# A change to a kernel

A Trainium2 kernel in raw Bass. Each change is traced through the code before it is run; then its result is given, and at the end why.

## The inputs

The reference program's inputs, by name, type and shape:

~~~text
L0_attn_x: float32 [4, 256, 256]
L0_attn_Wq: float32 [256, 2048]
L0_attn_Wk: float32 [256, 512]
L0_attn_Wv: float32 [256, 512]
L0_attn_Wo: float32 [2048, 256]
L0_ffn_gate_w: float32 [16, 256]
L0_ffn_sgate_w: float32 [1, 256]
L0_ffn_w13: float32 [16, 352, 256]
L0_ffn_w2: float32 [16, 256, 176]
L0_ffn_shared_gate_up_w: float32 [1408, 256]
L0_ffn_shared_down_w: float32 [256, 704]
L0_c: float32 [4, 256]
L0_wmod: float32 [256, 1536]
~~~

## The kernel

This version passes the check below. Parts that the changes do not touch are left out, as marked.

~~~python
from contextlib import ExitStack
import concourse.bass as bass
from concourse import mybir
F32 = mybir.dt.float32
F32R = mybir.dt.float32r
BF16 = mybir.dt.bfloat16
ACT = mybir.ActivationFunctionType
ALU = mybir.AluOpType
AX_X = mybir.AxisListType.X
P = 128
BATCH, SEQ, HID = 4, 256, 256
KC = HID // P
NT = SEQ // P
HEADS, KV, HD = 16, 4, 128
UNITS = HEADS // 2
EXPERTS, INNER, SHARED, TOP_K = 16, 176, 704, 4
CHUNKS = -(-(EXPERTS * INNER + SHARED) // P)
GATES = EXPERTS + 1
GW = 32
EPS = 1e-5
MASKED = -3.0e38
SENTINEL = -5.0
HALF = BATCH * SEQ // 2
RAW = 4
FFN_RING = 4
EARLY = 4
SPLITS = 10
LOOKAHEAD = 3
def build(nc, x_d, wq_d, wk_d, wv_d, wo_d, gate_d, up_d, down_d, c_d, wmod_d,
          cos_d, sin_d, ident_d, causal_d, select_d, out_d):
    with ExitStack() as ctx:
        def sb(name, shape, dt):
            return ctx.enter_context(nc.sbuf_tensor(name, shape, dt))
        def sem(name):
            return ctx.enter_context(nc.semaphore(name))
# ... lines 36 to 74 left out
        gate_sign = sb("gate_sign", [P, BATCH, 2, KC], F32)
        ones = sb("ones", [P, P], F32)
        stats = sb("stats", [P, BATCH + 1, NT, 6], F32)
        mv = sb("mv", [P, BATCH + 1, NT, 2], F32)
# ... lines 79 to 91 left out
        left20 = sb("left20", [P, NT, EXPERTS + 4], F32)
        coef = sb("coef", [P, NT, GATES], F32)
        rest = sb("rest", [P, 2, NT, GATES], F32)
        piece = sb("piece", [P, 2, NT, GATES], BF16)
        pieces = sb("pieces", [P, NT, 3, GW], F32)
        flat = wq[:, 0, :, :].rearrange("p c n -> p (c n)")
        flat2 = wq[:, 1, :, :].rearrange("p c n -> p (c n)")
# ... lines 99 to 106 left out
        bank = [ctx.enter_context(nc.psum_tensor(f"bank{i}", [P, 512], F32)) for i in range(8)]
# ... lines 108 to 135 left out
        d_ok, y_read, x1_ok = (sem(n) for n in ("d_ok", "y_read", "x1_ok"))
        lt_ok, lt_out, l_ok, rmax_ok, rexp_ok, r_step, piece_step, pieces_ok, cT_ok, coefs_ok = (sem(n) for n in (
            "lt_ok", "lt_out", "l_ok", "rmax_ok", "rexp_ok", "r_step", "piece_step", "pieces_ok", "cT_ok", "coefs_ok"))
        w_in = [sem(f"w_in{i}") for i in range(FFN_RING)]
        w_hi, w_lo = (sem(n) for n in ("w_hi", "w_lo"))
# ... lines 141 to 149 left out
        def piece_of(w, w_v, cols):
            return w_v[:, :, cols], w[:, :, :, cols], KC
        q4 = [piece_of(wq, wq_v, slice(g * 512, (g + 1) * 512)) for g in range(KV)]
        all_k = slice(0, KV * HD)
        o4 = [(wo_v[:, 4 * r:4 * r + 4, :], wo[:, :, 4 * r:4 * r + 4, :], 4) for r in range(4)]
        splits = [piece_of(wk, wk_v, all_k), q4[0], q4[1], piece_of(wv, wv_v, all_k), q4[2], o4[0], q4[3], o4[1], o4[2], o4[3]]
        K_SPLIT, V_SPLIT = 0, 3
        Q_SPLIT = [1, 2, 4, 6]
        O_SPLIT = [5, 7, 8, 9]
        BY_POOL = (1, 5, 9)
        def wait_split(engine, i):
            engine.wait_ge(hi_split, i + 1)
            if i in BY_POOL:
                engine.wait_ge(pool_lo, len([j for j in BY_POOL if j <= i]))
            else:
                engine.wait_ge(dve_lo, i + 1 - len([j for j in BY_POOL if j <= i]))
        def raw_piece(i):
            return raw[:, i % RAW, :].rearrange("p (c n) -> p c n", c=splits[i][2])
        def norm1(b):
            return 0 if isinstance(b, int) and b == 0 else 2 * b - 1
        def norm2(b):
            return 2 * BATCH - 1 if isinstance(b, int) and b == BATCH - 1 else 2 * b + 2
        def s_ring(s, half):
            return s % 2 if isinstance(s, int) else half
        def stats1(b):
            return 0 if isinstance(b, int) and b == 0 else 1
        def stats2(b):
            return 2 + b
        OF_NORM2 = slice(BATCH, BATCH + 1)
        ROUTING_STEPS, PIECES_STEPS = 6, 5
        PASSES = ((1, 0), (0, 1), (0, 0))
# ... lines 181 to 202 left out
            def load_chunk(c, slot):
                sp.dma_start(raw[:, slot, 0:512], up_d[bass.ds(c, 1), :, :].rearrange("a p n -> p (a n)")).then_inc(w_in[slot], 16)
                sp.dma_start(raw[:, slot, 512:768], down_d[bass.ds(c, 1), :, :].rearrange("a p n -> p (a n)")).then_inc(w_in[slot], 16)
# ... lines 206 to 220 left out
        def _(pe):
            def norm_transposes(l):
                pe.wait_ge(z_ok, l + 1)
                zT = misc[:, :].rearrange("p (c n) -> p c n", c=KC)
                for c in range(KC):
                    for t in range(NT):
                        last = nc.tensor.transpose(zT[:, c, t * P:(t + 1) * P], z[:, t, c * P:(c + 1) * P], ident[:, :])
                last.then_inc(zT_ok, 1)
# ... lines 229 to 241 left out
            def project_k(b, g):
                n = 0
                for c in range(KC):
                    for ws, xsel in PASSES:
                        mm = nc.tensor.matmul(misc[:, 0:SEQ], wk[:, ws, c, g * HD:(g + 1) * HD],
                                              hT[:, xsel, c, bass.ds(b * SEQ, SEQ)], start=(n == 0), stop=(n == 3 * KC - 1))
                        n += 1
                mm.then_inc(k_ok, 1)
            def project_v(b, t):
                at_start = isinstance(b, int) and b == 0
                if t == 0 and not at_start:
                    pe.wait_ge(h_stat_ok, b)
                n = 0
                for c in range(KC):
                    for hs, ws in PASSES:
                        h = hT if at_start else h_stat
                        mm = nc.tensor.matmul(misc[:, :], h[:, hs, c, t * P:(t + 1) * P], wv[:, ws, c, :],
                                              start=(n == 0), stop=(n == 3 * KC - 1))
                        n += 1
                mm.then_inc(v_ok, 1)
# ... lines 262 to 279 left out
            def prob_transposes(b, p):
                u, r = UNITS * b + p, p % 2
                pe.wait_ge(norm_ok, u + 1)
                if not (isinstance(b, int) and b == 0 and p == 0):
                    pe.wait_ge(pT_lo, u)
                for j in range(2):
                    for n, dst in enumerate((p0_ps[:, j, 0:P], p0_ps[:, j, P:SEQ], p1_ps[:, j, :])):
                        at = (3 * j + n) * P
                        tr = nc.tensor.transpose(dst, prob[:, r, at:at + P], ident[:, :])
                tr.then_inc(pT_ok, 1)
# ... lines 290 to 321 left out
            def router_logits(b):
                pe.wait_ge(h_lo, norm2(b) + 1)
                n = 0
                for c in range(KC):
                    for ws, xsel in PASSES:
                        mm = nc.tensor.matmul(misc[0:GW, 0:SEQ], gw[:, ws, c, :], hT[:, xsel, c, bass.ds(b * SEQ, SEQ)],
                                              start=(n == 0), stop=(n == 3 * KC - 1))
                        n += 1
                mm.then_inc(lt_ok, 1)
            def logit_transposes(b):
                pe.wait_ge(lt_out, b + 1)
                for t in range(NT):
                    tr = nc.tensor.transpose(misc[:, t * P:(t + 1) * P], lt[:, t * P:(t + 1) * P], ident[:, :])
                tr.then_inc(l_ok, 1)
            def coef_transposes(b):
                pe.wait_ge(pieces_ok, b + 1)
                for t in range(NT):
                    tr = nc.tensor.transpose(misc[0:3 * GW, t * P:(t + 1) * P], pieces[:, t].rearrange("p a n -> p (a n)"), ident[:, :])
                tr.then_inc(cT_ok, 1)
            def gate_or_up(s, c, slot, half, i):
# ... lines 342 to 356 left out
            def coef_rows(s, c, half):
                if not (isinstance(s, int) and s == 0):
                    pe.wait_ge(scaled_ok, s)
                nc.tensor.matmul(c_ps[:, :], select[:, bass.ds(c * P, P)], coefT[:, half * HALF:(half + 1) * HALF],
                                 start=True, stop=True).then_inc(c_ok, 1)
            def down(s, slot, half, opening=False):
                pe.wait_ge(a_lo, s + 1)
                for t in range(4):
                    for n, (as_, ws) in enumerate(PASSES):
                        mm = nc.tensor.matmul(y2_ps[2 * half + t // 2][:, t % 2, :], actT[:, s_ring(s, half), as_, t * P:(t + 1) * P],
                                              w_dn[:, slot, ws, :], start=(opening and t % 2 == 0 and n == 0), stop=False, skip_group_check=True)
                mm.then_inc(down_ok, 1)
            def step(s, c, slot, half):
                gate_or_up(s, c, slot, half, 0)
                gate_or_up(s, c, slot, half, 1)
                coef_rows(s, c, half)
            def modulation(part, fields):
                for j, field in enumerate(fields):
                    for ko in range(KC):
                        at = (field - 2 * part) * HID + ko * P
                        for c in range(KC):
                            mm = nc.tensor.matmul(mod_ps[part][:, j, ko, :], wmod[part][:, c, at:at + P], ce[:, 2, c, :],
                                                  start=(c == 0), stop=(c == KC - 1))
                mm.then_inc(mod_cols, 1)
            def gate_rows(b):
                pe.wait_ge(diag_ok, b + 1)
                nc.tensor.matmul(misc[:, :], ones[:, :], ybuf[:, :, :].rearrange("p t n -> p (t n)"), start=True, stop=True).then_inc(mod_rows, 1)
            pe.wait_ge(in_mod, 16)
            pe.wait_ge(c_step, 4)
# ... lines 386 to 401 left out
            def batch(b, first, last):
                for p in range(UNITS):
# ... lines 404 to 440 left out
                    ahead = p + LOOKAHEAD
                    if ahead < UNITS or not last:
                        if first and ahead < UNITS and ahead % 2 == 0:
                            wait_split(pe, Q_SPLIT[ahead // 2])
# ... lines 445 to 530 left out
            def chunk_pair(i):
                for slot in range(2):
                    for half in range(2):
                        at = 2 * slot + half
                        step(4 * i + at, 2 * i + slot, slot, half)
                        if at > 0:
                            down(4 * i + at - 1, (at - 1) // 2, (at - 1) % 2)
                        else:
                            down(4 * i - 1, 1, 1)
# ... lines 540 to 550 left out
        def _(act):
            nc.scalar.preload_act_table(ACT.Exp)
            def h_split(l, b):
                act.wait_ge(h_ok, l + 1)
                nc.scalar.activation(hT[:, 0, :, bass.ds(b * SEQ, SEQ)], hbuf[:, :, :], ACT.Copy).then_inc(h_hi, 1)
            def h_copy(b):
                for s in range(2):
                    i = nc.scalar.activation(h_stat[:, s], hT[:, s, :, bass.ds(b * SEQ, SEQ)], ACT.Copy)
                i.then_inc(h_stat_ok, 1)
            def split_hi(i):
                act.wait_ge(raw_in[i % RAW], 16 * (i // RAW + 1))
                nc.scalar.activation(splits[i][1][:, 0], raw_piece(i), ACT.Copy).then_inc(hi_split, 1)
            def rotate_q(b, p):
                u, r = UNITS * b + p, p % 2
                act.wait_ge(q_ok, u + 1)
                if not (isinstance(b, int) and b == 0 and p < 2):
                    act.wait_ge(q_lo, u - 1)
                nc.scalar.activation(rot[0:64, r], q_ps[64:128, :, :], ACT.Copy)
                nc.scalar.activation(rot[64:128, r], q_ps[0:64, :, :], ACT.Copy).then_inc(q_rot, 1)
            def rotate_k(b, g):
                n = KV * b + g
                act.wait_ge(k_ok, n + 1)
                if not (isinstance(b, int) and b == 0 and g == 0):
                    act.wait_ge(k_lo, n)
                nc.scalar.activation(krot[0:64, :], misc[64:128, 0:SEQ], ACT.Copy)
                nc.scalar.activation(krot[64:128, :], misc[0:64, 0:SEQ], ACT.Copy).then_inc(k_rot, 1)
# ... lines 577 to 589 left out
            def pT_split(b, p):
                u = UNITS * b + p
                act.wait_ge(pT_ok, u + 1)
                if not (isinstance(b, int) and b == 0 and p == 0):
                    act.wait_ge(o_ok, u)
                nc.scalar.activation(pT[:, 0, 0:2 * SEQ], bank[4][:, :], ACT.Copy).then_inc(pT_hi, 1)
                nc.scalar.activation(pT[:, 0, 2 * SEQ:], bank[5][:, 0:2 * P], ACT.Copy).then_inc(pT_hi, 1)
            def o_split(b, p):
                u = UNITS * b + p
                act.wait_ge(o_ok, u + 1)
                if not (isinstance(b, int) and b == 0 and p == 0):
                    act.wait_ge(d_ok, u)
                nc.scalar.activation(oT[:, 0], o_ps[:, :, :], ACT.Copy).then_inc(o_hi, 1)
            def v_split(b, t):
                act.wait_ge(v_ok, NT * b + t + 1)
                if t == 0 and not (isinstance(b, int) and b == 0):
                    act.wait_ge(o_ok, UNITS * b)
                nc.scalar.activation(v[:, 0, t, :], misc[:, :], ACT.Copy).then_inc(v_hi, 1)
            def router_exps(b):
                act.wait_ge(rmax_ok, b + 1)
                lg = misc[:, 0:NT * P].rearrange("p (t n) -> p t n", t=NT)
                for t in range(NT):
                    nc.scalar.activation(rexp[:, t, :], lg[:, t, 0:EXPERTS], ACT.Exp, bias=rmax[:, t:t + 1], accum_out=rtot[:, 0, t:t + 1])
                nc.scalar.activation(sg[:, 0], lg[:, :, EXPERTS:GATES], ACT.Exp, scale=-1.0).then_inc(rexp_ok, 1)
            def rows_copy(b):
                act.wait_ge(mod_rows, b + 1)
                nc.scalar.activation(gates[:, b].rearrange("p j n -> p (j n)"), misc[:, :], ACT.Copy).then_inc(rows_out, 1)
# ... lines 617 to 629 left out
            def batch(b, first, last):
                for p in range(UNITS):
                    if p == 0:
                        v_split(b, 0)
                    if not first and p == 3:
                        h_split(norm2(b - 1), b - 1)
                    if not first and not last and p == 5:
                        router_exps(b - 1)
                    if last and p == UNITS - 1:
                        nc.scalar.preload_act_table(ACT.Silu)
                        silu_of(0, 0)
                    pT_split(b, p)
                    if last and p == 5:
                        router_exps(b - 1)
                    if first and p in (2, 6):
                        rows_copy({2: 0, 6: 2}[p])
                    if not last and p == 4:
                        h_split(norm1(b + 1), b + 1)
                    if p < UNITS - 1:
                        exps(b, p + 1)
                    elif not last:
                        exps(b + 1, 0)
                    if p == 0:
                        v_split(b, 1)
                    ahead = p + LOOKAHEAD
                    if ahead < UNITS or not last:
                        ab, ap = (b, ahead) if ahead < UNITS else (b + 1, ahead - UNITS)
                        if ap % 2 == 0:
                            rotate_k(ab, ap // 2)
                        rotate_q(ab, ap)
                    if last and p == UNITS - 1:
                        break
                    if first and p == 0:
                        split_hi(4)
                    if first and p == 1:
                        split_hi(6)
                    if first and p in (0, 1, 3, 4):
                        split_hi({0: 5, 1: 7, 3: 8, 4: 9}[p])
                    if not last and p == 6:
                        h_copy(b + 1)
                    if last and p in (4, 5):
                        for slot in range(2 * p - 8, 2 * p - 6):
                            weights_hi(0, slot, True)
                    o_split(b, p)
                    if first and p in (4, 6):
                        rows_copy({4: 1, 6: 3}[p])
            def weights_hi(i, slot, first):
                if first:
                    act.wait_ge(w_in[slot], 32)
                    act.wait_ge(q_ok, UNITS * BATCH)
                else:
                    act.wait_ge(w_in[slot], 32 * i)
                    act.wait_ge(down_ok, 4 * i - 2 + 2 * slot)
                nc.scalar.activation(gu_at[slot][:, 0:512], raw[:, slot, 0:512], ACT.Copy)
                nc.scalar.activation(w_dn[:, slot, 0], raw[:, slot, 512:768], ACT.Copy).then_inc(w_hi, 1)
            def silu_of(s, half):
                act.wait_ge(g_ok, s + 1)
                if not (isinstance(s, int) and s < 2):
                    act.wait_ge(prod_ok, s - 1)
                nc.scalar.activation(silu[s_ring(s, half)], g_ps[:, :], ACT.Silu).then_inc(silu_ok, 1)
            def act_hi(s, half):
                act.wait_ge(scaled_ok, s + 1)
                if not (isinstance(s, int) and s < 2):
                    act.wait_ge(down_ok, s - 1)
                nc.scalar.activation(actT[:, s_ring(s, half), 0, :], scaled[s_ring(s, half)], ACT.Copy).then_inc(a_hi, 1)
# ... lines 695 to 716 left out
            def chunk_pair(i, last):
                for slot in range(2):
                    for half in range(2):
                        at = 2 * slot + half
                        silu_of(4 * i + at, half)
                        act_hi(4 * i + at, half)
                        if at == 2 and not last:
                            weights_hi(i + 1, 0, False)
                        if at == 0:
                            weights_hi(i, 1, False)
# ... lines 727 to 730 left out
        def _(dve):
            def norm_stats(n, at, rows):
                for k, x in enumerate(rows):
                    for t in range(NT):
                        i = nc.vector.bn_stats(stats[:, at.start + k, t, :], x[:, t, :])
                i.then_inc(ln_step, 1)
                dve.wait_ge(ln_step, 3 * n + 1)
                nc.vector.memset(ve[:, at], EPS)
                for k in range(len(rows)):
                    for t in range(NT):
                        i = nc.vector.bn_aggr(mv[:, at.start + k, t, :], stats[:, at.start + k, t, :])
                i.then_inc(ln_step, 1)
                dve.wait_ge(ln_step, 3 * n + 2)
                nc.vector.tensor_tensor(ve[:, at], mv[:, at, :, 1], ve[:, at], ALU.add).then_inc(ln_step, 1)
            def x_of(b):
                return xs[:, bass.ds(b, 1)].rearrange("p a t n -> p (a t) n")
            def normalize(l, n, at, b):
                dve.wait_ge(rstd_ok, n + 1)
                if not (isinstance(l, int) and l == 0):
                    dve.wait_ge(zT_ok, l)
                for t in range(NT):
                    i = nc.vector.tensor_scalar(z[:, t, :], x_of(b)[:, t, :], mv[:, bass.ds(at, 1), t, 0],
                                                rstd[:, bass.ds(at, 1), t], ALU.subtract, ALU.mult)
                i.then_inc(z_ok, 1)
            def modulate(l, b, shift):
                dve.wait_ge(zT_ok, l + 1)
                if not (isinstance(l, int) and l == 0):
                    dve.wait_ge(h_lo, l)
                zT = misc[:, :].rearrange("p (c n) -> p c n", c=KC)
                for c in range(KC):
                    i = nc.vector.tensor_scalar(hbuf[:, c, :], zT[:, c, :], modc[:, shift + 1, c, bass.ds(b, 1)],
                                                modc[:, shift, c, bass.ds(b, 1)], ALU.mult, ALU.add)
                i.then_inc(h_ok, 1)
            def h_rest(l, b):
                dve.wait_ge(h_hi, l + 1)
                at = bass.ds(b * SEQ, SEQ)
                nc.vector.tensor_tensor(hT[:, 1, :, at], hbuf[:, :, :], hT[:, 0, :, at].bitcast(F32), ALU.subtract).then_inc(h_lo, 1)
            def split_lo(i):
                dve.wait_ge(hi_split, i + 1)
                nc.vector.tensor_tensor(splits[i][1][:, 1], raw_piece(i), splits[i][1][:, 0].bitcast(F32), ALU.subtract).then_inc(dve_lo, 1)
            def q_times_cos(b, p):
                u, r = UNITS * b + p, p % 2
                dve.wait_ge(q_rot, u + 1)
                if not (isinstance(b, int) and b == 0 and p < 2):
                    dve.wait_ge(q_add, u - 1)
                nc.vector.tensor_tensor(qcos[:, r], q_ps[:, :, :], cosT[:, :].unsqueeze(1).to_broadcast([P, 2, SEQ]), ALU.mult).then_inc(q_cos, 1)
            def k_times_cos(b, g):
                n = KV * b + g
                dve.wait_ge(k_rot, n + 1)
                if not (isinstance(b, int) and b == 0 and g == 0):
                    dve.wait_ge(k_lo, n)
                nc.vector.tensor_tensor(kcos, misc[:, 0:SEQ], cosT[:, :], ALU.mult).then_inc(k_cos, 1)
            def q_split(b, p):
                u, r = UNITS * b + p, p % 2
                dve.wait_ge(q_add, u + 1)
                if not (isinstance(b, int) and b == 0 and p < 2):
                    dve.wait_ge(s_ok, u - 1)
                nc.vector.tensor_copy(qT[:, r, 0], rot[:, r]).then_inc(q_hi, 1)
                dve.wait_ge(q_hi, u + 1)
                nc.vector.tensor_tensor(qT[:, r, 1], rot[:, r], qT[:, r, 0].bitcast(F32), ALU.subtract).then_inc(q_lo, 1)
            def k_split(b, g):
                n, r = KV * b + g, g % 2
                dve.wait_ge(k_add, n + 1)
                if not (isinstance(b, int) and b == 0 and g < 2):
                    dve.wait_ge(s_ok, 2 * n - 2)
                nc.vector.tensor_copy(kT[:, r, 0, :], krot).then_inc(k_hi, 1)
                dve.wait_ge(k_hi, n + 1)
                nc.vector.tensor_tensor(kT[:, r, 1, :], krot, kT[:, r, 0, :].bitcast(F32), ALU.subtract).then_inc(k_lo, 1)
            def maxima(b, p):
                u, r = UNITS * b + p, p % 2
                dve.wait_ge(s_ok, u + 1)
                if not (isinstance(b, int) and b == 0 and p < 2):
                    dve.wait_ge(exp_ok, u - 1)
                nc.vector.tensor_reduce(nmax[:, r, 0, :], s0_ps[:, :, :], AX_X, ALU.max, negate=True)
                nc.vector.tensor_reduce(nmax[:, r, 1, :], s1_ps[:, :, :], AX_X, ALU.max, negate=True).then_inc(max_ok, 1)
            def reciprocals(b, p):
                u, r = UNITS * b + p, p % 2
                dve.wait_ge(exp_ok, u + 1)
                if not (isinstance(b, int) and b == 0 and p < 2):
                    dve.wait_ge(norm_ok, u - 1)
                nc.vector.reciprocal(rsum[:, r, :, 0:1], sums[:, r, :, 0:1])
                nc.vector.reciprocal(rsum[:, r, :, 1:3], sums[:, r, :, 1:2].to_broadcast([P, 2, 2])).then_inc(rsum_ok, 1)
            def pT_rest(b, p):
                u = UNITS * b + p
                for n, (lo, hi, bk) in enumerate(((0, 2 * SEQ, 4), (2 * SEQ, 2 * SEQ + 2 * P, 5))):
                    dve.wait_ge(pT_hi, 2 * u + n + 1)
                    i = nc.vector.tensor_tensor(pT[:, 1, lo:hi], bank[bk][:, 0:hi - lo], pT[:, 0, lo:hi].bitcast(F32), ALU.subtract)
                i.then_inc(pT_lo, 1)
            def o_rest(b, p):
                u = UNITS * b + p
                dve.wait_ge(o_hi, u + 1)
                nc.vector.tensor_tensor(oT[:, 1], o_ps[:, :, :], oT[:, 0].bitcast(F32), ALU.subtract).then_inc(o_lo, 1)
            def v_rest(b, t):
                dve.wait_ge(v_hi, NT * b + t + 1)
                nc.vector.tensor_tensor(v[:, 1, t, :], misc[:, :], v[:, 0, t, :].bitcast(F32), ALU.subtract).then_inc(v_lo, 1)
            def clamp_gates():
                dve.wait_ge(mod_cols, 2)
                for j in range(2):
                    nc.vector.tensor_scalar(modc[:, 2 + j], mod_ps[1][:, j], float(j), None, ALU.add)
                nc.vector.tensor_copy(gate_cols[:, :, :, :], mod_ps[1][:, 2:4].rearrange("p j k b -> p b j k")).then_inc(cols_out, 1)
                g, sign = gate_cols[:, :, :, :], gate_sign[:, :, :, :]
                dve.wait_ge(cols_out, 2)
                nc.vector.tensor_scalar(sign, g, 0.0, 2.0, ALU.is_ge, ALU.mult).then_inc(gates_step, 1)
                dve.wait_ge(gates_step, 1)
                nc.vector.tensor_scalar(sign, sign, -1.0, None, ALU.add).then_inc(gates_step, 1)
                dve.wait_ge(gates_step, 2)
                nc.vector.tensor_tensor(g, g, sign, ALU.mult).then_inc(gates_step, 1)
                dve.wait_ge(gates_step, 3)
                nc.vector.scalar_tensor_tensor(g, g, 0.25, sign, ALU.max, ALU.mult).then_inc(gates_step, 1)
            def gate_y(b):
                dve.wait_ge(d_ok, UNITS * (b + 1))
                if not (isinstance(b, int) and b == 0):
                    dve.wait_ge(x1_ok, b)
                ga = gates[:, bass.ds(b, 1), 0, :].to_broadcast([P, NT, HID])
                nc.vector.tensor_tensor(ybuf[:, :, :], y_ps[:, :, :], ga, ALU.mult).then_inc(y_read, 1)
            def logits_out(b):
                dve.wait_ge(lt_ok, b + 1)
                if not (isinstance(b, int) and b == 0):
                    dve.wait_ge(l_ok, b)
                nc.vector.tensor_copy(lt[0:GW, :], misc[0:GW, 0:SEQ]).then_inc(lt_out, 1)
            def router_max(b):
                dve.wait_ge(l_ok, b + 1)
                lg = misc[:, 0:NT * P].rearrange("p (t n) -> p t n", t=NT)
                nc.vector.tensor_reduce(rmax[:, :], lg[:, :, 0:EXPERTS], AX_X, ALU.max, negate=True).then_inc(rmax_ok, 1)
            def routing(b):
                count = [0]
                def after_it(i):
                    i.then_inc(r_step, 1)
                    count[0] += 1
                    dve.wait_ge(r_step, ROUTING_STEPS * b + count[0])
                dve.wait_ge(rexp_ok, b + 1)
                after_it(nc.vector.reciprocal(rtot[:, 1, :], rtot[:, 0, :]))
                for t in range(NT):
                    i = nc.vector.tensor_scalar(probs20[:, t, 0:EXPERTS], rexp[:, t, :], rtot[:, 1, t:t + 1], None, ALU.mult)
                after_it(i)
                nc.vector.tensor_scalar(sg[:, 1], sg[:, 0], 1.0, None, ALU.add)
                for t in range(NT):
                    i = nc.vector.max(top8[:, t, :], probs20[:, t, 0:EXPERTS])
                after_it(i)
                after_it(nc.vector.memset(top8[:, :, TOP_K:8], SENTINEL))
                if not (isinstance(b, int) and b == 0):
                    dve.wait_ge(pieces_ok, b)
                nc.vector.reciprocal(coef[:, :, EXPERTS:GATES], sg[:, 1])
                for t in range(NT):
                    i = nc.vector.match_replace(left20[:, t, :], top8[:, t, :], probs20[:, t, :], -1.0)
                after_it(i)
                after_it(nc.vector.scalar_tensor_tensor(coef[:, :, 0:EXPERTS], left20[:, :, 0:EXPERTS], 0.0, probs20[:, :, 0:EXPERTS],
                                                        ALU.is_lt, ALU.mult))
            def coefs_out(b):
                dve.wait_ge(cT_ok, b + 1)
                nc.vector.tensor_copy(coefT[:, bass.ds(b * SEQ, SEQ)], misc[0:3 * GW, 0:SEQ]).then_inc(coefs_ok, 1)
            def product(s, half):
                r = s_ring(s, half)
                dve.wait_ge(silu_ok, s + 1)
                dve.wait_ge(u_ok, s + 1)
                if not (isinstance(s, int) and s < 2):
                    dve.wait_ge(scaled_ok, s - 1)
                nc.vector.tensor_tensor(prod[r], u_ps[:, :], silu[r], ALU.mult).then_inc(prod_ok, 1)
            def scale(s, half):
                r = s_ring(s, half)
                dve.wait_ge(prod_ok, s + 1)
                dve.wait_ge(c_ok, s + 1)
                if not (isinstance(s, int) and s < 2):
                    dve.wait_ge(a_lo, s - 1)
                nc.vector.tensor_tensor(scaled[r], c_ps[:, :], prod[r], ALU.mult).then_inc(scaled_ok, 1)
            def act_rest(s, half):
                r = s_ring(s, half)
                dve.wait_ge(a_hi, s + 1)
                nc.vector.tensor_tensor(actT[:, r, 1, :], scaled[r], actT[:, r, 0, :].bitcast(F32), ALU.subtract).then_inc(a_lo, 1)
            nc.vector.memset(ones[:, :], 1.0)
            nc.vector.memset(pieces[:, :, :, :], 0.0)
            nc.vector.memset(lt[:, :], 0.0)
            nc.vector.memset(probs20[:, :, EXPERTS:EXPERTS + 4], SENTINEL).then_inc(coefs_ok, 1)
            dve.wait_ge(c_step, 1)
            nc.vector.tensor_scalar(ce[:, 1], ce[:, 0], 1.0, None, ALU.add).then_inc(c_step, 1)
            dve.wait_ge(c_step, 2)
            nc.vector.reciprocal(ce[:, 0], ce[:, 1]).then_inc(c_step, 1)
            dve.wait_ge(c_step, 3)
            nc.vector.tensor_tensor(ce[:, 2], ce[:, 0], cT[:, :, :], ALU.mult).then_inc(c_step, 1)
            dve.wait_ge(in_x, 16)
            norm_stats(0, slice(0, 1), [x_of(0)])
            normalize(0, 0, 0, 0)
            split_lo(0)
            dve.wait_ge(mod_cols, 1)
            for j in range(2):
                i = nc.vector.tensor_scalar(modc[:, j], mod_ps[0][:, j], float(j), None, ALU.add)
            i.then_inc(cols_out, 1)
            dve.wait_ge(cols_out, 1)
            modulate(0, 0, 0)
            h_rest(0, 0)
            dve.wait_ge(in_ident, 16)
            nc.vector.tensor_copy(ident_bf[:, :], ident[:, :]).then_inc(consts, 2)
            dve.wait_ge(in_x_rest, 16)
            norm_stats(1, slice(1, BATCH), [x_of(n) for n in range(1, BATCH)])
            split_lo(2)
            dve.wait_ge(in_rope, 32)
            k_times_cos(0, 0)
            q_times_cos(0, 0)
            k_split(0, 0)
            split_lo(3)
            q_split(0, 0)
            q_times_cos(0, 1)
            maxima(0, 0)
            k_times_cos(0, 1)
            q_split(0, 1)
            reciprocals(0, 0)
            k_split(0, 1)
            q_times_cos(0, 2)
            def batch(b, first, last):
                for p in range(UNITS):
                    if p > 0:
                        o_rest(b, p - 1)
                    elif not first:
                        o_rest(b - 1, UNITS - 1)
                    if not first and p == 3:
                        h_rest(norm2(b - 1), b - 1)
                    if not first and p == 5:
                        logits_out(b - 1)
                    if p < UNITS - 1:
                        maxima(b, p + 1)
                    elif not last:
                        maxima(b + 1, 0)
                    if p == 0:
                        v_rest(b, 0)
                    if not first and p == 5:
                        router_max(b - 1)
                    if last and p == UNITS - 1:
                        product(0, 0)
                    pT_rest(b, p)
                    if not first and p == 6:
                        routing(b - 1)
                        if not last:
                            reciprocals(b, p + 1)
                    if not first and p == 7:
                        coefs_out(b - 1)
                    if not first and p == 2:
                        normalize(norm2(b - 1), stats2(b - 1), BATCH, b - 1)
                    if not last and p == 3:
                        normalize(norm1(b + 1), 1, b + 1, b + 1)
                    if not last and p == 4:
                        modulate(norm1(b + 1), b + 1, 0)
                    ahead = p + LOOKAHEAD - 1
                    if ahead < UNITS or not last:
                        ab, ap = (b, ahead) if ahead < UNITS else (b + 1, ahead - UNITS)
                        if ap % 2 == 0 and not (first and p == 0):
                            k_split(ab, ap // 2)
                        q_split(ab, ap)
                    if not last and p == 4:
                        h_rest(norm1(b + 1), b + 1)
                    if last and p == UNITS - 1:
                        scale(0, 0)
                        break
                    if p < UNITS - 1:
                        if first or last or p != 6:
                            reciprocals(b, p + 1)
                    else:
                        reciprocals(b + 1, 0)
                    if p == 0:
                        v_rest(b, 1)
                    ahead = p + LOOKAHEAD
                    if ahead < UNITS or not last:
                        ab, ap = (b, ahead) if ahead < UNITS else (b + 1, ahead - UNITS)
                        if ap % 2 == 0:
                            k_times_cos(ab, ap // 2)
                        q_times_cos(ab, ap)
                    if first and p < 4:
                        split_lo((4, 6, 7, 8)[p])
                    if first and p == 0:
                        clamp_gates()
                    if first and p == 1:
                        dve.wait_ge(in_gw, 16)
                        nc.vector.tensor_copy(gw[:, 0], gw_raw[:, :, :]).then_inc(gw_split, 1)
                        dve.wait_ge(gw_split, 1)
                        nc.vector.tensor_tensor(gw[:, 1], gw_raw[:, :, :], gw[:, 0].bitcast(F32), ALU.subtract)
                    if not first and p == 0:
                        gate_y(b - 1)
                    if not first and p == 1:
                        dve.wait_ge(x1_ok, b)
                        norm_stats(stats2(b - 1), OF_NORM2, [x_of(b - 1)])
                    if not first and p == 2:
                        modulate(norm2(b - 1), b - 1, 2)
            batch(0, True, False)
            with dve.Fori(1, BATCH - 1) as b:
                batch(b, False, False)
            batch(BATCH - 1, False, True)
            def product(s, half):
                r = s_ring(s, half)
                dve.wait_ge(silu_ok, s + 1)
                dve.wait_ge(u_ok, s + 1)
                if not (isinstance(s, int) and s < 2):
                    dve.wait_ge(scaled_ok, s - 1)
                nc.vector.tensor_tensor(prod[r], u_ps[:, :], silu[r], ALU.mult).then_inc(prod_ok, 1)
            def scale(s, half):
                r = s_ring(s, half)
                dve.wait_ge(prod_ok, s + 1)
                dve.wait_ge(c_ok, s + 1)
                if not (isinstance(s, int) and s < 2):
                    dve.wait_ge(a_lo, s - 1)
                nc.vector.tensor_tensor(scaled[r], c_ps[:, :], prod[r], ALU.mult).then_inc(scaled_ok, 1)
            def act_rest(s, half):
                r = s_ring(s, half)
                dve.wait_ge(a_hi, s + 1)
                nc.vector.tensor_tensor(actT[:, r, 1, :], scaled[r], actT[:, r, 0, :].bitcast(F32), ALU.subtract).then_inc(a_lo, 1)
            b = BATCH - 1
            act_rest(0, 0)
            o_rest(b, UNITS - 1)
            product(1, 0)
            gate_y(b)
            scale(1, 0)
            dve.wait_ge(x1_ok, BATCH)
            norm_stats(stats2(b), OF_NORM2, [x_of(b)])
            act_rest(1, 0)
            normalize(norm2(b), stats2(b), BATCH, b)
            modulate(norm2(b), b, 2)
            h_rest(norm2(b), b)
            product(2, 0)
            scale(2, 0)
            logits_out(b)
            act_rest(2, 0)
            router_max(b)
            product(3, 0)
            scale(3, 0)
            act_rest(3, 0)
            routing(b)
            product(4, 1)
            coefs_out(b)
            scale(4, 1)
            act_rest(4, 1)
            for s in range(EARLY + 1, 2 * EARLY):
                product(s, 1)
                scale(s, 1)
                act_rest(s, 1)
            with dve.Fori(FFN_RING // 2, CHUNKS // 2) as i:
                for at in range(4):
                    product(4 * i + at, at % 2)
                    scale(4 * i + at, at % 2)
                    act_rest(4 * i + at, at % 2)
            for b in range(BATCH):
                dve.wait_ge(down_ok, 2 * CHUNKS - 1 + b // 2)
                nc.vector.tensor_tensor(z[:, :, :] if b % 2 else ybuf[:, :, :], y2_ps[b],
                                        gates[:, b, 1, :].unsqueeze(1).to_broadcast([P, NT, HID]), ALU.mult).then_inc(yg_ok, 1)
                dve.wait_ge(yg_ok, b + 1)
                nc.vector.tensor_tensor(xs[:, b], z[:, :, :] if b % 2 else ybuf[:, :, :], xs[:, b], ALU.add).then_inc(x2_ok, 1)
        @block.gpsimd
        def _(pool):
            def power(n, at):
                pool.wait_ge(ln_step, 3 * n + 3)
                if not (isinstance(n, int) and n <= stats2(0)):
                    pool.wait_ge(z_ok, norm2(n - 3) + 1)
                nc.gpsimd.tensor_tensor(rstd[:, at], ve[:, at], neg_half[:, at], ALU.pow).then_inc(rstd_ok, 1)
            def split_lo(i):
                pool.wait_ge(hi_split, i + 1)
                nc.gpsimd.tensor_tensor(splits[i][1][:, 1], raw_piece(i), splits[i][1][:, 0].bitcast(F32), ALU.subtract).then_inc(pool_lo, 1)
            def q_rope(b, p):
                u, r = UNITS * b + p, p % 2
                pool.wait_ge(q_rot, u + 1)
                nc.gpsimd.tensor_tensor(rot[:, r], rot[:, r], sinT[:, :].unsqueeze(1).to_broadcast([P, 2, SEQ]), ALU.mult).then_inc(q_sin, 1)
                pool.wait_ge(q_sin, u + 1)
                pool.wait_ge(q_cos, u + 1)
                nc.gpsimd.tensor_tensor(rot[:, r], rot[:, r], qcos[:, r], ALU.add).then_inc(q_add, 1)
            def k_rope(b, g):
                n = KV * b + g
                pool.wait_ge(k_rot, n + 1)
                nc.gpsimd.tensor_tensor(krot, krot, sinT[:, :], ALU.mult).then_inc(k_sin, 1)
                pool.wait_ge(k_sin, n + 1)
                pool.wait_ge(k_cos, n + 1)
                nc.gpsimd.tensor_tensor(krot, krot, kcos, ALU.add).then_inc(k_add, 1)
            def norm_probs(b, p):
                u, r = UNITS * b + p, p % 2
                pool.wait_ge(rsum_ok, u + 1)
                e = prob[:, r, :].rearrange("p (k n) -> p k n", k=6)
                by = rsum[:, r].rearrange("p h k -> p (h k)").unsqueeze(2).to_broadcast([P, 6, P])
                nc.gpsimd.tensor_tensor(e, e, by, ALU.mult).then_inc(norm_ok, 1)
            def add_x(b):
                pool.wait_ge(y_read, b + 1)
                at = xs[:, bass.ds(b, 1)].rearrange("p a t n -> p (a t) n")
                nc.gpsimd.tensor_tensor(at, at, ybuf[:, :, :], ALU.add).then_inc(x1_ok, 1)
            def gate_diagonals(b):
                if b == 0:
                    pool.wait_ge(gates_step, 4)
                else:
                    pool.wait_ge(mod_rows, b)
                nc.gpsimd.tensor_tensor(ybuf[:, :, :].rearrange("p t (c n) -> p (t c) n", c=KC), ident[:, :].unsqueeze(1).to_broadcast([P, 2 * KC, P]),
                                        gate_cols[:, b].rearrange("p j k -> p (j k)").unsqueeze(2).to_broadcast([P, 2 * KC, P]), ALU.mult).then_inc(diag_ok, 1)
            def coef_pieces(b):
                count = [0]
                def after_it(i):
                    i.then_inc(piece_step, 1)
                    count[0] += 1
                    pool.wait_ge(piece_step, PIECES_STEPS * b + count[0])
                pool.wait_ge(r_step, ROUTING_STEPS * (b + 1))
                after_it(nc.gpsimd.tensor_copy(piece[:, 0], coef[:, :, :]))
                if not (isinstance(b, int) and b == 0):
                    pool.wait_ge(cT_ok, b)
                nc.gpsimd.tensor_copy(pieces[:, :, 0, 0:GATES], piece[:, 0])
                after_it(nc.gpsimd.tensor_tensor(rest[:, 0], coef[:, :, :], piece[:, 0], ALU.subtract))
                after_it(nc.gpsimd.tensor_copy(piece[:, 1], rest[:, 0]))
                nc.gpsimd.tensor_copy(pieces[:, :, 1, 0:GATES], piece[:, 1])
                after_it(nc.gpsimd.tensor_tensor(rest[:, 1], rest[:, 0], piece[:, 1], ALU.subtract))
                after_it(nc.gpsimd.tensor_copy(piece[:, 0], rest[:, 1]))
                nc.gpsimd.tensor_copy(pieces[:, :, 2, 0:GATES], piece[:, 0]).then_inc(pieces_ok, 1)
            nc.gpsimd.memset(neg_half[:, :, :], -0.5).then_inc(half_ok, 1)
            pool.wait_ge(half_ok, 1)
            power(0, slice(0, 1))
            split_lo(1)
            pool.wait_ge(in_rope, 32)
            k_rope(0, 0)
            q_rope(0, 0)
            power(1, slice(1, BATCH))
            q_rope(0, 1)
            k_rope(0, 1)
            norm_probs(0, 0)
            q_rope(0, 2)
            def batch(b, first, last):
                for p in range(UNITS):
                    if not first and p == 1:
                        add_x(b - 1)
                    if first and p == 5:
                        split_lo(9)
                    if first and p in (1, 3, 5, 6):
                        gate_diagonals({1: 0, 3: 1, 5: 2, 6: 3}[p])
                    if p < UNITS - 1:
                        norm_probs(b, p + 1)
                    elif not last:
                        norm_probs(b + 1, 0)
                    if not first and p == 6:
                        coef_pieces(b - 1)
                    ahead = p + LOOKAHEAD
                    if ahead < UNITS or not last:
                        ab, ap = (b, ahead) if ahead < UNITS else (b + 1, ahead - UNITS)
                        if ap % 2 == 0:
                            k_rope(ab, ap // 2)
                        if not first and p == 1:
                            power(stats2(b - 1), OF_NORM2)
                        q_rope(ab, ap)
                    if last and p >= UNITS - EARLY:
                        weights_lo(0, p - UNITS + EARLY, True)
                    if first and p == 0:
                        split_lo(5)
            def weights_lo(i, slot, first):
                pool.wait_ge(w_hi, 2 * i + slot + 1)
                nc.gpsimd.tensor_tensor(gu_at[slot][:, 512:1024], raw[:, slot, 0:512], gu_at[slot][:, 0:512].bitcast(F32), ALU.subtract)
                nc.gpsimd.tensor_tensor(w_dn[:, slot, 1], raw[:, slot, 512:768], w_dn[:, slot, 0].bitcast(F32), ALU.subtract).then_inc(w_lo, 1)
            batch(0, True, False)
            with pool.Fori(1, BATCH - 1) as b:
                batch(b, False, False)
            batch(BATCH - 1, False, True)
            add_x(BATCH - 1)
            power(stats2(BATCH - 1), OF_NORM2)
            coef_pieces(BATCH - 1)
            with pool.Fori(FFN_RING // 2, CHUNKS // 2) as i:
                for slot in range(2):
                    weights_lo(i, slot, False)
def _constants(np):
    f = np.float32
    inv = f(1.0) / np.power(f(10000.0), np.arange(0, HD, 2, dtype=f) / f(HD)).astype(f)
    ang = np.arange(SEQ, dtype=f)[None, :] * inv[:, None]
    root = f(HD ** -0.25)
    cos = np.concatenate([np.cos(ang), np.cos(ang)]) * root
    sin = np.concatenate([-np.sin(ang), np.sin(ang)]) * root
    causal = np.tile(np.where(np.arange(P)[None, :] > np.arange(P)[:, None], f(MASKED), f(0)), (1, 2))
    select = np.zeros((3 * GW, CHUNKS * P), f)
    for n in range(EXPERTS * INNER + SHARED):
        e = min(n // INNER, EXPERTS)
        select[[e, GW + e, 2 * GW + e], n] = 1
    return cos.astype(f), sin.astype(f), np.eye(P, dtype=f), causal.astype(f), select
def kernel(**inputs):
    import numpy as np
    import ml_dtypes
    import concourse.bacc as bacc
    from concourse.bass_utils import run_bass_kernel_spmd
    i = {k[3:]: np.asarray(a) for k, a in inputs.items()}
    pad = CHUNKS * P - EXPERTS * INNER - SHARED
    def features(w, shared):
        rows = [w.reshape(EXPERTS * INNER, HID), shared, np.zeros((pad, HID), w.dtype)]
        return np.concatenate(rows).reshape(CHUNKS, P, HID)
    def as_stationary(w):
        return w.reshape(CHUNKS, P, KC, P).transpose(0, 3, 2, 1)
    gate = features(i["ffn_w13"][:, :INNER], i["ffn_shared_gate_up_w"][:SHARED])
    up = features(i["ffn_w13"][:, INNER:], i["ffn_shared_gate_up_w"][SHARED:])
    gate_up = np.stack([as_stationary(gate), as_stationary(up)], 3).reshape(CHUNKS, P, 2 * KC * P)
    down = features(i["ffn_w2"].transpose(0, 2, 1), i["ffn_shared_down_w"].T)
    router = np.zeros((HID, GW), np.float32)
    router[:, :EXPERTS] = i["ffn_gate_w"].T
    router[:, EXPERTS] = i["ffn_sgate_w"][0]
    c = i["c"].T.reshape(KC, P, BATCH).transpose(1, 0, 2).reshape(P, KC * BATCH)
    cos, sin, ident, causal, select = _constants(np)
    arrays = {
        "x_dram": i["attn_x"], "wq_dram": i["attn_Wq"], "wk_dram": i["attn_Wk"], "wv_dram": i["attn_Wv"],
        "wo_dram": i["attn_Wo"], "router_dram": router, "gate_up_dram": gate_up, "down_dram": down,
        "c_dram": c, "wmod_dram": i["wmod"], "cos_dram": cos, "sin_dram": sin, "ident_dram": ident,
        "causal_dram": causal.astype(ml_dtypes.bfloat16), "select_dram": select.astype(ml_dtypes.bfloat16),
    }
    arrays = {k: np.ascontiguousarray(a) for k, a in arrays.items()}
    nc = bacc.Bacc("TRN2", target_bir_lowering=False, num_devices=1)
    args = [nc.dram_tensor(k, a.shape, mybir.dt.from_np(a.dtype), kind="ExternalInput").ap() for k, a in arrays.items()]
    out = nc.dram_tensor("out_dram", (BATCH, SEQ, HID), F32, kind="ExternalOutput").ap()
    build(nc, *args, out)
    r = run_bass_kernel_spmd(nc, [arrays], core_ids=[0])
    return r.results[0]["out_dram"]
~~~

## The check

Each version is built for the chip and then run in the instruction-level simulator with its race detector on. The run must end, and the outputs must be finite and agree with the reference within bounds. A version can fail by a data race, a semaphore race, a deadlock, NaN or inf, wrong values, a read of memory that it has not written, or a refusal by the build. The simulator fills memory that was never written with NaN and refuses most reads of bytes that still belong to an earlier tile. The race detector takes semaphore waits and drains, with what follows from them, as order. Queue order serves between TensorE's matmuls and transposes, except in the row-tile case below; on another engine it does not order a compute instruction's write after an earlier compute instruction's read, whatever the distance. It also counts as data races, when nothing orders them, two engines on one PSUM bank and 32-partition quadrant, reads included; two matmuls from different row tiles of one tiling mode into one bank and quadrant; and two Pool instructions in which different Q7 cores both read or both write the same 16 partitions, the cores being counted from each operand's start partition. A wait on an engine's compute instruction covers its earlier compute instructions. Most reads of SBUF or PSUM bytes last written under another tensor's name are refused, padding included.

## Change 1, to the kernel above

~~~diff
--- before.py
+++ after.py
@@ -957,10 +957,6 @@
                     if last and p == UNITS - 1:
                         product(0, 0)
                     pT_rest(b, p)
-                    if not first and p == 6:
-                        routing(b - 1)
-                        if not last:
-                            reciprocals(b, p + 1)
                     if not first and p == 7:
                         coefs_out(b - 1)
                     if not first and p == 2:
@@ -981,8 +977,7 @@
                         scale(0, 0)
                         break
                     if p < UNITS - 1:
-                        if first or last or p != 6:
-                            reciprocals(b, p + 1)
+                        reciprocals(b, p + 1)
                     else:
                         reciprocals(b + 1, 0)
                     if p == 0:
@@ -1009,6 +1004,8 @@
                         norm_stats(stats2(b - 1), OF_NORM2, [x_of(b - 1)])
                     if not first and p == 2:
                         modulate(norm2(b - 1), b - 1, 2)
+                    if not first and p == 6:
+                        routing(b - 1)
             batch(0, True, False)
             with dve.Fori(1, BATCH - 1) as b:
                 batch(b, False, False)
@@ -1118,17 +1115,20 @@
                     i.then_inc(piece_step, 1)
                     count[0] += 1
                     pool.wait_ge(piece_step, PIECES_STEPS * b + count[0])
+                def same(out, x):
+                    one = ones[:, 0:NT * GATES].rearrange("p (t n) -> p t n", t=NT)
+                    return nc.gpsimd.tensor_tensor(out, x, one, ALU.mult)
                 pool.wait_ge(r_step, ROUTING_STEPS * (b + 1))
-                after_it(nc.gpsimd.tensor_copy(piece[:, 0], coef[:, :, :]))
+                after_it(same(piece[:, 0], coef[:, :, :]))
                 if not (isinstance(b, int) and b == 0):
                     pool.wait_ge(cT_ok, b)
-                nc.gpsimd.tensor_copy(pieces[:, :, 0, 0:GATES], piece[:, 0])
+                same(pieces[:, :, 0, 0:GATES], piece[:, 0])
                 after_it(nc.gpsimd.tensor_tensor(rest[:, 0], coef[:, :, :], piece[:, 0], ALU.subtract))
-                after_it(nc.gpsimd.tensor_copy(piece[:, 1], rest[:, 0]))
-                nc.gpsimd.tensor_copy(pieces[:, :, 1, 0:GATES], piece[:, 1])
+                after_it(same(piece[:, 1], rest[:, 0]))
+                same(pieces[:, :, 1, 0:GATES], piece[:, 1])
                 after_it(nc.gpsimd.tensor_tensor(rest[:, 1], rest[:, 0], piece[:, 1], ALU.subtract))
-                after_it(nc.gpsimd.tensor_copy(piece[:, 0], rest[:, 1]))
-                nc.gpsimd.tensor_copy(pieces[:, :, 2, 0:GATES], piece[:, 0]).then_inc(pieces_ok, 1)
+                after_it(same(piece[:, 0], rest[:, 1]))
+                same(pieces[:, :, 2, 0:GATES], piece[:, 0]).then_inc(pieces_ok, 1)
             nc.gpsimd.memset(neg_half[:, :, :], -0.5).then_inc(half_ok, 1)
             pool.wait_ge(half_ok, 1)
             power(0, slice(0, 1))
@@ -1147,14 +1147,14 @@
                         add_x(b - 1)
                     if first and p == 5:
                         split_lo(9)
+                    if not first and p == 7:
+                        coef_pieces(b - 1)
                     if first and p in (1, 3, 5, 6):
                         gate_diagonals({1: 0, 3: 1, 5: 2, 6: 3}[p])
                     if p < UNITS - 1:
                         norm_probs(b, p + 1)
                     elif not last:
                         norm_probs(b + 1, 0)
-                    if not first and p == 6:
-                        coef_pieces(b - 1)
                     ahead = p + LOOKAHEAD
                     if ahead < UNITS or not last:
                         ab, ap = (b, ahead) if ahead < UNITS else (b + 1, ahead - UNITS)
~~~

### Trace

1. The diff, in order.
 - Hunk 1 (DVE `batch`): `routing(b - 1)` and a special `reciprocals(b, p + 1)` leave the place after `pT_rest` at p = 6.
 - Hunk 2: `reciprocals(b, p + 1)` now runs in its ordinary place for every p < 7.
 - Hunk 3: `routing(b - 1)` goes to the end of iteration p = 6. It touches rexp, rtot, sg, probs20, top8, left20, coef, rexp_ok, pieces_ok and r_step.
 - Hunk 4 (Pool `coef_pieces`): five copies into piece and pieces, plus the last one, become `same`, a multiply by `ones[:, 0:34]`.
 - Hunk 5 (Pool `batch`): `coef_pieces(b - 1)` moves from p = 6, after `norm_probs(b, 7)`, to p = 7, before `norm_probs(b + 1, 0)`.

2. Does each reciprocal run once? Before, a middle batch ran `reciprocals(b, 7)` after routing, and the guard skipped the later one. The last batch used the ordinary place, since `last` is true. Now p = 0..6 each run one, and p = 7 runs `reciprocals(b + 1, 0)` except in the last batch, which breaks. rsum_ok therefore still reaches u + 1 for every u. The order of increments is the same.

3. Does `reciprocals(b, 7)` lose an ordering wait? It carries `dve.wait_ge(exp_ok, u + 1)` and `dve.wait_ge(norm_ok, u - 1)`. It reads sums and writes rsum; routing touches neither. Nothing is lost.

4. The waits that leave with routing: rexp_ok, six r_step values, and pieces_ok for b > 0. Between its old and new places in p = 6, DVE runs `k_split(b + 1, 0)`, `q_split(b + 1, 0)`, `reciprocals(b, 7)` and `q_times_cos(b + 1, 1)` in a middle batch. They use krot, kT, rot, qT, sums, rsum, q_ps, qcos and cosT under k_add, k_hi, s_ok, q_add, q_hi, exp_ok, norm_ok and q_rot waits. None touches misc, rexp or coef. In the last batch only `reciprocals(b, 7)` lies there, because ahead is 8 and 9. Order is not weakened.

5. r_step counts. Routing calls `after_it` for the reciprocal, probs20, max, memset, match_replace and the final product: six, equal to `ROUTING_STEPS`. Routing index 0 waits up to 6, index 1 from 7 to 12, and the last call, index 3, up to 24. Each value has one increment source, so no wait can be met by another.

6. Reuse of routing's buffers. For index 1, coef is rewritten after `dve.wait_ge(pieces_ok, b)`, b = 1, which follows all Pool reads of coef for index 0. rexp and sg are rewritten by `router_exps` after rmax_ok; router_max is later on DVE than the previous routing, and a wait covers earlier instructions of that engine. This closes regardless of the shift within p = 6.

7. Operand legality of `same`. GATES is 17 and NT is 2, so 34 columns fit in the 128 of `ones`. The rearranged view is [P, 2, 17], as are coef, piece[:, k], rest[:, k] and pieces[:, :, k, 0:17]. All are in SBUF and start at partition 0; Pool is barred from PSUM. Mixing BF16 and F32 inputs already happens in the subtraction of piece from coef. Writing BF16 from F32 happened in the copy. No accumulation is involved.

8. Value. The Trainium skill's GPSIMD page says the ordinary elementwise path computes in fp32. Multiplying by 1.0 is then exact, and the output rounding to BF16 gives the same first piece as a cast. The remainder chain is intact.

9. Who writes `ones` before Pool reads it? `nc.vector.memset(ones[:, :], 1.0)` is the first memset that DVE issues. Pool reads after `pool.wait_ge(r_step, ROUTING_STEPS * (b + 1))`, whose increments are later on DVE and cover that memset. The name is the same. PE's `gate_rows` also reads `ones`, but no printed line writes it again.

10. Races inside `coef_pieces`. The skill warns that consecutive Pool instructions are not a barrier between cores. Here every operand starts at partition 0, so core k stays on its own 16 partitions. The step waits are 5b + 1..5b + 5, equal to `PIECES_STEPS`. The overwrite of piece[:, 0] by rest[:, 1] comes after the step-4 wait, which covers the earlier reads. Across batches, the final read of piece[:, 0] raises pieces_ok; the next routing waits for that before finishing r_step, and Pool waits for r_step. The rewrite of pieces waits for `cT_ok`. All are ordered.

11. Pool's new neighbours. In the last batch at p = 6, `weights_lo(0, 2, True)` now precedes `coef_pieces(2)`. It has its own `w_hi` wait for 3, met by Act at p = 5, after `q_ok` 32. It writes gu_at[2] and w_dn; the printed overlay names are views of wq, whose use q_ok covers. The full gu_at definition is left out. `norm_probs(b + 1, 0)` now follows the pieces and keeps its rsum_ok wait.

12. Does a cycle form in a middle batch? With b = 1, DVE reaches routing(0) only after `q_times_cos(2, 1)`, which needs q_rot 18, so Act's `rotate_q(2, 1)`, so q_ok 18 from PE's projection ahead of p = 6. Pool reaches coef_pieces(0) only after `q_rope(2, 1)`, needing the same q_rot and q_cos. Then pieces_ok 1 lets `coef_transposes(0)` run, cT_ok 1 follows, and DVE consumes it in `coefs_out(0)` at p = 7, after `pT_rest(1, 7)`.

13. So PE must issue its projection for (2, 1) before coef_transposes(0). PE's batch is partly left out and this call is not printed. Placed before the p = 6 projection, it would close a cycle; placed in p = 7, it would not close this one. The printed consumer at p = 7 points to p = 7 without settling it.

14. With coef_transposes in p = 7, is anything else circular? `norm_probs(1, 7)` stays in Pool's p = 6 ahead of the pieces, so prob_transposes(1, 7) is free. DVE's maxima(2, 0) and pT_rest(1, 7) precede coefs_out and do not need cT_ok. Act's p = 7 work before `rotate_k(2, 1)` needs no DVE result beyond maxima. k_times_cos(2, 1) comes after coefs_out, so misc use keeps its sequence.

15. Last batch, b = 3. At p = 6 DVE has no q_times_cos before routing(2); it needs only rexp_ok 3 from Act p = 5. Pool then runs coef_pieces(2) at p = 7. `product(0, 0)` on DVE precedes coefs_out(2) as before and waits for silu_ok and u_ok; the weights for slots 0 to 2 are split earlier on Pool. No printed edge leads back.

16. Weighing. No race or value fault appears. The riskiest access is Pool's new read of `ones`, closed by the r_step wait. The only open danger is a deadlock through PE's unprinted place for coef_transposes; printed lines show no cycle. The forecast is a pass.

Verdict before the run: it passes the check (chance of passing: 76 in 100).

### Result

The version passed the check.

## Why change 1 passed

A near version deadlocked:

~~~text
DeadlockException: Deadlock detected!
simulate(): machine quiescent with 10 timeline(s) still parked — deadlock:
  Core 0: PL waits for DVE, DVE waits for PE, PE waits for PL.
  The program has branches, so an instruction said to be still to come may never run.
  Core 0: PL is stuck at I-4767 (TensorTensor, kernel.py:1118): r_step (Sem171) is 0 and must be >= 6. DVE I-4377 (Reciprocal, kernel.py:862) would add 1, but comes 182 instructions after I-5018, where DVE is stuck; 5 more instructions would add to it.
[cut]
~~~

From that version to this one:

~~~diff
--- before.py
+++ after.py
@@ -1005,4 +1005,6 @@
                     if not first and p == 2:
                         modulate(norm2(b - 1), b - 1, 2)
+                    if not first and p == 6:
+                        routing(b - 1)
             batch(0, True, False)
             with dve.Fori(1, BATCH - 1) as b:
~~~

The easiest break was the removal of `routing(b - 1)` from DVE's p = 6: Pool's `coef_pieces(b - 1)` and DVE's own `coefs_out(b - 1)` at p = 7 both depend on it. The added `if not first and p == 6: routing(b - 1)` keeps it ahead of both.

In the first loop trip, b = 1, its six `after_it` calls bring r_step to 6. That meets Pool's `pool.wait_ge(r_step, ROUTING_STEPS * (b + 1))` for index 0. Pool then raises pieces_ok, PE's `coef_transposes` raises cT_ok, and `coefs_out(0)` can go on.

The near version differs only by lacking those two lines. Its message shows Pool stuck at a TensorTensor, the first `same`, with r_step 0 where 6 is needed. The DVE Reciprocal that would add 1, with 5 more behind it, lies 182 instructions past DVE's stop. It fits the one remaining call, the tail's `routing(b)`. DVE's stop is likely `coefs_out(0)` on cT_ok 1, and PE's likely `coef_transposes` on pieces_ok 1; the message names only the ring of Pool, DVE and PE. The rule comes from the code's waits: the increments must precede, on DVE's queue, any wait that depends on them.

On a chip. No chip run of this version is shown, and a pass in the simulator leaves that open.

The trace in hindsight. The forecast was right. Step 12 decided it: routing(0), then the pieces, then `coefs_out(0)`.

Step 14, "needs no DVE result beyond maxima", is false. Act's `pT_split(1, 7)` waits for pT_ok 16. PE's transposes for it wait for pT_lo 15 and norm_ok 16, so they need DVE's `pT_rest(1, 6)` and `reciprocals(1, 7)`. Both are issued at p = 6, before `coefs_out(0)`, so no cycle follows.

Step 15, "it needs only rexp_ok 3", is false. `routing(2)` also waits for pieces_ok 2, raised by `coef_pieces(1)` in the batch before.

Step 13 rested on PE's unprinted call and guessed p = 7 from its consumer. The pass settles that this call makes no cycle. Step 11 also rested on the left-out `gu_at`.

To carry over. When a block that raises a semaphore moves later on its queue, check that it is still called inside the loop, and before the first wait on that queue which depends on its increments through other engines. A later call after the loop cannot serve that wait.
